# A change to a kernel

A Trainium2 kernel in raw Bass. Each change is traced through the code before it is run; then its result is given, and at the end why.

## The inputs

From the reference program:

~~~python
kernel_name = 'mk_adaln_d1_jaxref_r4_8b40f5'
~~~

The reference program's inputs, by name, type and shape:

~~~text
L0_attn_x: float32 [4, 1024, 256]
L0_attn_Wq: float32 [256, 256]
L0_attn_bq: float32 [256]
L0_attn_Wk: float32 [256, 256]
L0_attn_bk: float32 [256]
L0_attn_Wv: float32 [256, 256]
L0_attn_bv: float32 [256]
L0_ffn_gate_w: float32 [256, 8]
L0_ffn_dense_1_w: float32 [8, 1024, 256]
L0_ffn_dense_1_b: float32 [8, 1024]
L0_ffn_dense_2_w: float32 [8, 256, 512]
L0_ffn_dense_2_b: float32 [8, 256]
L0_c: float32 [4, 256]
L0_wmod: float32 [256, 1536]
~~~

## The kernel

This version passes the check below. Parts that the changes do not touch are left out, as marked.

~~~python
import math
from contextlib import ExitStack
import numpy as np
import concourse.bass as bass
from concourse import mybir
ALU = mybir.AluOpType
ACT = mybir.ActivationFunctionType
F32 = mybir.dt.float32
BF16 = mybir.dt.bfloat16
FP16 = mybir.dt.float16
I32 = mybir.dt.int32
U32 = mybir.dt.uint32
AX_X = mybir.AxisListType.X
P = 128
BATCH, SEQ, D = 4, 1024, 256
TOKENS = BATCH * SEQ
KD = D // P
EXPERTS, HID = 8, 512
KF = HID // P
TOP_K = 2
BLK = 512
NBLK = TOKENS // BLK
TPB = BLK // P
TILES = TOKENS // P
PAIRS = TOKENS * TOP_K
PCOLS = PAIRS // P
SUB = 2
MT = SUB * P
MOE_TILES = PAIRS // MT + EXPERTS - 1
SLOT_COLS = SUB * MOE_TILES
EPS_UNIT, EPS_LN = 1e-8, 1e-5
ALPHA, LIMIT = 1.702, 9.0
KEY, VAL, QRY = 0, 1, 2
SX, SW, SH = 8.0, 64.0, 16.0
SUP = SX * SW
GLU_TOP = LIMIT / (1.0 + math.exp(-ALPHA * LIMIT))
QUAD = MOE_TILES // 4
TE = 4 * (QUAD + 2)
HI, LO = 0, 1
SPLIT = ((HI, HI), (LO, HI), (HI, LO))
WCH = 1024
RE, IM = 0, 1
def psum_plan():
    items = []
    for t in range(-1, NBLK + 2):
        if t + 1 < NBLK:
            items += [("z", t + 1, i) for i in range(6)] + [("ny", t + 1, 0)]
        if 0 <= t < NBLK:
            items.append(("pre", t, 0))
        if t >= 2:
            items.append(("gate", t - 2, 0))
        if 0 <= t < NBLK:
            items.append(("row", t, 0))
    return {item: n for n, item in enumerate(items)}, items
def adaln_moe_kernel(nc, x, wqkv, bqkv, gate_w, w1, b1, w2, b2, c_t, wmod, dft, idft, ident, tri, iota, out):
    place, order = psum_plan()
    ROT = 4
    x_scratch = nc.dram_tensor("x_scratch", (TOKENS, D), F32).ap()
    h_scratch = nc.dram_tensor("h_scratch", (TOKENS, 2 * D), FP16).ap()
    y_scratch = nc.dram_tensor("y_scratch", (PAIRS, D), F32).ap()
    x_blk = x.rearrange("(t j p) d -> t p j d", p=P, j=TPB)
    xs_blk = x_scratch.rearrange("(t j p) d -> t p j d", p=P, j=TPB)
# ... lines 63 to 65 left out
    with ExitStack() as ctx:
        def sb(name, shape, dt=F32):
            return ctx.enter_context(nc.sbuf_tensor(name, shape, dt))
        def sem(name):
            return ctx.enter_context(nc.semaphore(name))
        def sems(name, n):
            return [sem(f"{name}{i}") for i in range(n)]
        w1_sb = sb("w1_sb", [P, 2, EXPERTS * KD * 2 * HID], FP16)
        w_stage = sb("w_stage", [P, 2, WCH])
        ident_sb = sb("ident_sb", [P, P])
        ident_h = sb("ident_h", [P, P], FP16)
        gb_bc = sb("gb_bc", [P, BATCH, D])
        gates = sb("gates", [P, TILES, EXPERTS])
        REGION = 33296
        region = sb("region", [P, REGION])
        cursor = [0]
        def carve(n):
            cursor[0] += n
            assert cursor[0] <= REGION, cursor
            return region[:, cursor[0] - n:cursor[0]]
        XS = 4
# ... lines 87 to 101 left out
        x2 = carve(TPB * D).rearrange("p (j d) -> p j d", j=TPB)
        h2_parts = carve(TPB * D).bitcast(FP16).rearrange("p (j a d) -> p j a d", j=TPB, a=2)
        mod_bc = carve(BATCH * 3 * D).rearrange("p (b m d) -> p b m d", b=BATCH, m=3)
        NF = 2 * P + 1
        w_spec = carve(3 * KD * NF).rearrange("p (c k f) -> p c k f", c=3, k=KD)
        idft_sb = carve(2 * D).rearrange("p (r d) -> p r d", r=2)
        idft_ga = carve(2 * 2 * D).rearrange("p (s r d) -> p s r d", s=2, r=2)
        gate_h = carve(KD * EXPERTS).bitcast(FP16).rearrange("p (a k e) -> p a k e", a=2, k=KD)
        tri_sb = carve(2 * P).rearrange("p (a n) -> p a n", a=2)
        bias_f = carve(9)
# ... lines 112 to 124 left out
        mod_tmp = s_flat[:, 0:BATCH * D].rearrange("p (b d) -> p b d", b=BATCH)
        wraw = m_flat[:, 0:3 * KD * D].rearrange("p (c k d) -> p c k d", c=3, k=KD)
        silu_rep = p_flat[:, 0:KD * BATCH * P].rearrange("p (k b m) -> p k b m", k=KD, b=BATCH)
        dft_sb = uk[:, :, :].rearrange("p r n -> p (r n)")[:, 0:KD * NF].rearrange("p (k f) -> p k f", k=KD)
        alt_rep = den[:, 0:P]
        bq_sb = rec[:, 0:KD * 3].rearrange("p (k c) -> p k c", k=KD)
        c_sb = rec[:, 16:16 + KD * BATCH].rearrange("p (k b) -> p k b", k=KD)
        c_sig = rec[:, 32:32 + KD * BATCH].rearrange("p (k b) -> p k b", k=KD)
        c_silu = rec[:, 48:48 + KD * BATCH].rearrange("p (k b) -> p k b", k=KD)
        gate_sb = rec[:, 64:64 + KD * EXPERTS].rearrange("p (k e) -> p k e", k=KD)
        cursor[0] = 0
        w2_sb = carve(EXPERTS * KF * D).bitcast(FP16).rearrange("p (a n) -> p a n", a=2)
        b1_t = carve(EXPERTS * 2 * KF).rearrange("p (e a q) -> p e a q", e=EXPERTS, a=2)
        b2_bc = carve(EXPERTS * D)
        xg = carve(4 * SUB * D).bitcast(FP16).rearrange("p (s u d) -> p s u d", s=4, u=SUB)
        xg_t = carve(2 * SUB * D).bitcast(FP16).rearrange("p (s n) -> p s n", s=2)
        gs = carve(SUB * HID).rearrange("p (f n) -> p f n", f=KF)
        vv = carve(2 * SUB * HID).rearrange("p (s f n) -> p s f n", s=2, f=KF)
        hid = carve(2 * SUB * HID).bitcast(FP16).rearrange("p (s a f n) -> p s a f n", s=2, a=2, f=KF)
        y_sb = w_stage[:, 1, 0:2 * SUB * D].rearrange("p (s u d) -> p s u d", s=2, u=SUB)
        gather_idx = carve(SLOT_COLS).bitcast(I32)
        scatter_idx = carve(SLOT_COLS).bitcast(I32)
        te_word = carve(QUAD + 1).bitcast(I32)
        cursor[0] = max(cursor[0], NBLK * TOP_K * TPB * D)
        pair_w = carve(PCOLS).rearrange("p (k t) -> p k t", k=TOP_K)
        x2_lo = cursor[0]
        GRP = 8
        d_x = carve(TILES * D).rearrange("p (t j d) -> p t j d", t=NBLK, j=TPB)
        cursor[0] = x2_lo
        best = carve(TILES * 8).rearrange("p (t e) -> p t e", e=8)
        best_i = carve(TILES * 8).bitcast(U32).rearrange("p (t e) -> p t e", e=8)
# ... lines 156 to 167 left out
        lo_hot = carve(2 * GRP * P).rearrange("p (s c n) -> p s c n", s=2, c=GRP)
        hi_hot = carve(2 * GRP * SLOT_COLS).rearrange("p (s c n) -> p s c n", s=2, c=GRP)
        pair_no = carve(PCOLS)
        te_cmp = carve(TE * EXPERTS).rearrange("p (i e) -> p i e", e=EXPERTS)
        perm = carve(3 * SLOT_COLS).rearrange("p (a i) -> p a i", a=3)
        tile_e = carve(TE)
        words = carve(QUAD + 1)
        strict_f = carve(P)
        iota_all = carve(P + 1)
# ... lines 177 to 180 left out
        ps = ctx.enter_context(nc.psum_tensor("ps", [P, 8, 512], F32))
        TP, OUT, ROT0 = 0, 2, 4
        def rot(item):
            return ps[:, ROT0 + place[item] % ROT, :]
        const_in, wmod_in, wraw_in, w1_in, w2_in, bias_in = (sem(n) for n in (
            "const_in", "wmod_in", "wraw_in", "w1_in", "w2_in", "bias_in"))
        x_in = sems("x_in", XS)
        x2_out, h2_out = sem("x2_out"), sem("h2_out")
        (sig_done, silu_done, rep_done, pe_setup, act_setup, mod_mm, mod_copied, mod_ready, ga_ready,
# ... lines 190 to 193 left out
         ln2_agg, ln2_var, ln2_std, ln2_rstd, h2_mid, h2_ready, tp2_done, h2t_ready, gate_mm, gate_ready) = (
            sem(n) for n in (
                "sig_done silu_done rep_done pe_setup act_setup mod_mm mod_copied mod_ready ga_ready "
                "ln1_stats ln1_agg ln1_var ln1_std ln1_rstd n_ready tp_done ht_ready z_mm z_ready sq_ready "
                "mag_ready root_ready eps_ready den_ready all_ready rec_ready rkv_ready rq_ready uk_ready "
                "prod_ready scan_ready uq_ready x1_ready g_ready nymm ny_read ny_absd ny_rec ny_unitd ny_kvd "
                "pre_mm tot_read ny_sum ny_done row_mm row_ready idft_done x2_ready ln2_stats "
                "ln2_agg ln2_var ln2_std ln2_rstd h2_mid h2_ready tp2_done h2t_ready gate_mm gate_ready").split())
        (route, cast_done, rank_mm, w_exp, hi_made, perm_mm, tiles_ready, w_sub) = (
            sem(n) for n in "route cast_done rank_mm w_exp hi_made perm_mm tiles_ready w_sub".split())
        w_in = sems("w_in", 2)
        iota_in = sem("iota_in")
        w_scaled, w_hi, w_lo, gate_split, h2_hi, h2_lo, hid_hi, x2_in = (sem(n) for n in (
            "w_scaled w_hi w_lo gate_split h2_hi h2_lo hid_hi x2_in").split())
        gathered = sems("gathered", 4)
        scattered = sems("scattered", 2)
        (xg_tp, xgt_ready, up_g, up_v, gs_ready, gs_clip, v_ready, h_ready, hid_ready, down_done,
         y_ready, b1_ready) = (sem(n) for n in (
            "xg_tp xgt_ready up_g up_v gs_ready gs_clip v_ready h_ready hid_ready down_done "
            "y_ready b1_ready").split())
        d_in, d_out = sems("d_in", NBLK), sem("d_out")
        d_w1, d_w2, d_gb, d_ready = (sem(n) for n in "d_w1 d_w2 d_gb d_ready".split())
        block = ctx.enter_context(nc.Block())
        def bank_free(e, item):
            n = place[item] - ROT
            if n >= 0:
                kind, t, i = order[n]
                s, v = {"z": (z_ready, 6 * t + i + 1), "ny": (ny_read, t + 1), "pre": (ny_sum, 2 * t + 2),
                        "gate": (gate_ready, t + 1), "row": (row_ready, t + 1)}[kind]
                e.wait_ge(s, v)
        W1_CHUNKS = EXPERTS * KD * 2 * HID // WCH
        W_CHUNKS = W1_CHUNKS + EXPERTS * KF * D // WCH
        def load_weights(sp, n):
            if n >= 2:
                sp.wait_ge(w_hi, n - 1)
                sp.wait_ge(w_lo, n - 1)
            src = w1[:, n * WCH:(n + 1) * WCH] if n < W1_CHUNKS else w2[:, (n - W1_CHUNKS) * WCH:
                                                                         (n - W1_CHUNKS + 1) * WCH]
            sp.dma_start(w_stage[:, n % 2, :], src).then_inc(w_in[n % 2], 16)
        def parts_of(n):
            if n < W1_CHUNKS:
                return [w1_sb[:, a, n * WCH:(n + 1) * WCH] for a in (HI, LO)]
            return [w2_sb[:, a, (n - W1_CHUNKS) * WCH:(n - W1_CHUNKS + 1) * WCH] for a in (HI, LO)]
        @block.sync
        def _(sp):
# ... lines 239 to 252 left out
            for t in range(NBLK):
                sp.wait_ge(x2_ready, t + 1)
                sp.dma_start(xs_blk[t], x2).then_inc(x2_out, 16)
                if t + XS < NBLK:
                    sp.dma_start(x_sb[:, (t + XS) % XS], x_blk[t + XS]).then_inc(x_in[t % XS], 16)
                for n in (2 * t + 2, 2 * t + 3):
                    load_weights(sp, n)
                sp.wait_ge(h2_lo, t + 1)
                sp.dma_start(hs_blk[t], h2_parts.rearrange("p j a d -> p j (a d)")).then_inc(h2_out, 16)
            sp.wait_ge(gate_ready, NBLK)
            sp.wait_ge(x2_out, 16 * NBLK)
            sp.wait_ge(h2_out, 16 * NBLK)
            sp.wait_ge(tp2_done, KD * NBLK)
            sp.wait_ge(idft_done, NBLK)
            sp.dma_start(iota_all, iota).then_inc(iota_in, 16)
            for e in range(EXPERTS):
                if 2 * NBLK + 2 + e < W_CHUNKS:
                    load_weights(sp, 2 * NBLK + 2 + e)
            sp.dma_start(b1_t.rearrange("p e a q -> p (e a q)"), b1).then_inc(bias_in, 16)
            sp.dma_start(b2_bc, b2.partition_broadcast(P)).then_inc(bias_in, 16)
            sp.wait_ge(tiles_ready, 4)
            for t in range(NBLK):
                sp.wait_ge(y_ready, SLOT_COLS // NBLK * t + 1)
                sp.dma_start(d_x[:, t], xs_blk[t]).then_inc(x2_in, 16)
            sp.wait_ge(y_ready, SLOT_COLS)
            for i in range(2):
                sp.wait_ge(scattered[i], 16 * SUB * ((MOE_TILES + 1 - i) // 2))
            for t in range(NBLK):
                for k in range(TOP_K):
                    sp.dma_start(d_y[:, t, k], y_blk[k, t]).then_inc(d_in[t], 16)
            for t in range(NBLK):
                sp.wait_ge(d_ready, t + 1)
                sp.dma_start(out_blk[t], d_x[:, t]).then_inc(d_out, 16)
            sp.wait_ge(d_out, 16 * NBLK)
        @block.tensor
        def _(pe):
            def transform_weights():
                pe.wait_ge(const_in, 128)
                pe.wait_ge(wraw_in, 16)
                for c in range(3):
                    for kd in range(KD):
                        for ke in range(KD):
                            mm = pe.matmul(ps[:, c * KD + kd, 0:NF], wraw[:, c, ke, kd * P:(kd + 1) * P],
                                           dft_sb[:, ke, :], start=(ke == 0), stop=(ke == KD - 1))
                        mm.then_inc(pe_setup, 1)
                for r in range(3):
                    for ke in range(KD):
                        lhs = dft_sb[:, ke, r * P:(r + 1) * P] if r < 2 else alt_rep
                        mm = pe.matmul(ps[:, 6, 3 * r:3 * r + 3], lhs, bq_sb[:, ke, :],
                                       start=(ke == 0), stop=(ke == KD - 1))
                mm.then_inc(pe_setup, 1)
                pe.wait_ge(wmod_in, 16)
                pe.wait_ge(silu_done, 1)
                for w in range(2):
                    for kd in range(KD):
                        for ke in range(KD):
                            at = w * D + kd * P
                            mm = pe.matmul(ps[:, 7, (w * KD + kd) * BATCH:(w * KD + kd + 1) * BATCH],
                                           wmod_sb[:, ke, at:at + P], c_silu[:, ke, :],
                                           start=(ke == 0), stop=(ke == KD - 1))
                mm.then_inc(pe_setup, 1)
            def broadcast_modulation():
                pe.wait_ge(rep_done, 1)
                for b in range(BATCH):
                    for half in range(2):
                        n = 2 * b + half
                        pe.wait_ge(act_setup, n + 1)
                        for ke in range(KD):
                            mm = pe.matmul(ps[:, n, :], silu_rep[:, ke, b, :],
                                           wmod_sb[:, ke, (2 + 2 * half) * D:(4 + 2 * half) * D],
                                           start=(ke == 0), stop=(ke == KD - 1))
                        mm.then_inc(mod_mm, 1)
                pe.wait_ge(mod_copied, 2 * BATCH)
            def transpose_rows(src, t, done):
                for k in range(KD):
                    for j in range(TPB):
                        mm = pe.transpose(ps[:, TP + k, j * P:(j + 1) * P], src[:, j, k * P:(k + 1) * P],
                                          ident_sb[:])
                    mm.then_inc(done, 1)
            def project(t):
                pe.wait_ge(n_ready, TPB * (t + 1))
# ... lines 334 to 339 left out
                for i in range(6):
                    c, r = i // 2, i % 2
                    bank_free(pe, ("z", t, i))
                    for k in range(KD):
                        mm = pe.matmul(rot(("z", t, i)), w_spec[:, c, k, r * P:(r + 1) * P], h_t[:, k, :],
                                       start=(k == 0), stop=(k == KD - 1))
                    mm.then_inc(z_mm, 1)
                bank_free(pe, ("ny", t, 0))
                for j in range(TPB):
                    for k in range(KD):
                        mm = pe.matmul(rot(("ny", t, 0))[:, 3 * j:3 * j + 3], h_t[:, k, j * P:(j + 1) * P],
                                       w_spec[:, :, k, 2 * P], start=(k == 0), stop=(k == KD - 1))
                mm.then_inc(nymm, 1)
            def nyquist_sums(t):
                pe.wait_ge(ny_kvd, t + 1)
                bank_free(pe, ("pre", t, 0))
                pe.matmul(rot(("pre", t, 0))[:, 0:TPB], tri_sb[:, 0, :], ny_kv, start=True, stop=True)
                pe.matmul(rot(("pre", t, 0))[:, TPB:2 * TPB], tri_sb[:, 1, :], ny_kv, start=True,
                          stop=True).then_inc(pre_mm, 1)
            def gate_rows(t):
                pe.wait_ge(h2_lo, t + 1)
                pe.wait_ge(ht_ready, KD * min(t + 4, NBLK))
                for k in range(KD):
                    bank = ps[:, TP + k, :].bitcast(FP16)
                    for a in (HI, LO):
                        for j in range(TPB):
                            mm = pe.transpose(bank[:, a * BLK + j * P:a * BLK + (j + 1) * P],
                                              h2_parts[:, j, a, k * P:(k + 1) * P], ident_h[:])
                    mm.then_inc(tp2_done, 1)
            def gate(t):
                pe.wait_ge(h2t_ready, KD * (t + 1))
                bank_free(pe, ("gate", t, 0))
                for j in range(TPB):
                    n = 0
                    for k in range(KD):
                        cols = h_t[:, k, :].bitcast(FP16)
                        for xa, wa in SPLIT:
                            mm = pe.matmul(rot(("gate", t, 0))[:, j * EXPERTS:(j + 1) * EXPERTS],
                                           cols[:, xa * BLK + j * P:xa * BLK + (j + 1) * P], gate_h[:, wa, k, :],
                                           start=(n == 0), stop=(n == 3 * KD - 1))
                            n += 1
                mm.then_inc(gate_mm, 1)
            def nyquist_row(t):
                pe.wait_ge(ny_done, t + 1)
                bank_free(pe, ("row", t, 0))
                for j in range(TPB):
                    mm = pe.transpose(rot(("row", t, 0))[0:1, j * P:(j + 1) * P], ny_g[:, j:j + 1], ident_sb[:])
                mm.then_inc(row_mm, 1)
            def inverse(t):
                pe.wait_ge(row_ready, t + 1)
                pe.wait_ge(g_ready, 2 * (t + 1))
                pe.wait_ge(ga_ready, t // 2 + 1)
                if t >= 1:
                    pe.wait_ge(x2_ready, t)
                for j in range(TPB):
                    for r in range(2):
                        mm = pe.matmul(ps[:, OUT + j // 2, (j % 2) * D:(j % 2 + 1) * D],
                                       prod[:, 0, r, j * P:(j + 1) * P], idft_ga[:, (t // 2) % 2, r, :],
                                       start=(r == 0), stop=(r == 1))
                mm.then_inc(idft_done, 1)
            transform_weights()
            broadcast_modulation()
# ... lines 402 to 406 left out
                if 0 <= t < NBLK:
                    nyquist_sums(t)
                if t >= 2:
                    gate(t - 2)
                if 0 <= t < NBLK:
                    nyquist_row(t)
                    inverse(t)
            pe.wait_ge(cast_done, 1)
            pe.matmul(ps[:, 0, :], tri_b[:, 0, :], onehot_b, start=True, stop=True)
            pe.matmul(ps[:, 1, :], tri_b[:, 1, :], onehot_b, start=True, stop=True).then_inc(rank_mm, 1)
            for c in range(PCOLS):
                g = c // GRP % 2
                pe.wait_ge(hi_made, c + 1)
                pe.matmul(ps[:, 2, 0:SLOT_COLS], lo_hot[:, g, c % GRP, :], hi_hot[:, g, c % GRP, :],
                          start=(c == 0), stop=(c == PCOLS - 1)).then_inc(perm_mm, 1)
            XT, YB, GV = 0, 2, 4
            def rows_in(wait, s, q):
                pe.wait_ge(gathered[q], wait)
                for c in range(2 * KD):
                    for u in range(SUB):
                        mm = pe.transpose(ps[:, XT + s, :].bitcast(FP16)[:, c * MT + u * P:c * MT + (u + 1) * P],
                                          xg[:, q, u, c * P:(c + 1) * P], ident_h[:])
                mm.then_inc(xg_tp, 1)
            def up(t, s, e):
                pe.wait_ge(xgt_ready, t + 1)
                for half in range(2):
                    for a, freed, done in ((0, gs_ready, up_g), (1, v_ready, up_v)):
                        if not isinstance(t, int) or t >= 1:
                            pe.wait_ge(freed, 2 * t + half - 1)
                        for f in (2 * half, 2 * half + 1):
                            n = 0
                            for k in range(KD):
                                for wa in (HI, LO):
                                    w = w1_sb[:, wa, bass.ds(e * (KD * 2 * HID) + (k * 2 + a) * HID + f * P, P)]
                                    for xa in (HI, LO)[:2 - wa]:
                                        mm = pe.matmul(ps[:, GV + 2 * half + a, (f % 2) * MT:(f % 2 + 1) * MT], w,
                                                       xg_t[:, s, (xa * KD + k) * MT:(xa * KD + k + 1) * MT],
                                                       start=(n == 0), stop=(n == 3 * KD - 1))
                                        n += 1
                        mm.then_inc(done, 1)
            def down(t, s, e):
                pe.wait_ge(hid_ready, t + 1)
                if not isinstance(t, int) or t >= 2:
                    pe.wait_ge(y_ready, SUB * (t - 1))
                for u in range(SUB):
                    n = 0
                    for k in range(KF):
                        for wa in (HI, LO):
                            w = w2_sb[:, wa, bass.ds(e * (KF * D) + k * D, D)]
                            for xa in (HI, LO)[:2 - wa]:
                                mm = pe.matmul(ps[:, YB + s, u * D:(u + 1) * D], hid[:, s, xa, k, u * P:(u + 1) * P], w,
                                               start=(n == 0), stop=(n == 3 * KF - 1))
                                n += 1
                mm.then_inc(down_done, 1)
            def experts(n):
                word = pe.value_load(te_word[0:1, bass.ds(n, 1)], min_val=0, max_val=0x77777)
                return [word >> (4 * m) & 7 for m in range(5)]
            def four_turns(n):
                e = experts(n)
                for m in range(4):
                    t = 4 * n + m
                    up(t + 1, (m + 1) % 2, e[m + 1])
                    rows_in(16 * SUB * (n + 1 + (m + 2) // 4), m % 2, (m + 2) % 4)
                    down(t, m % 2, e[m])
            pe.wait_ge(w_hi, W_CHUNKS)
            pe.wait_ge(w_lo, W_CHUNKS)
            pe.wait_ge(tiles_ready, 4)
            rows_in(16 * SUB, 0, 0)
            rows_in(16 * SUB, 1, 1)
            e = experts(0)
            up(0, 0, e[0])
            four_turns(0)
            with pe.Fori(1, QUAD) as n:
                four_turns(n)
            e = experts(QUAD)
            t = 4 * QUAD
            up(t + 1, 1, e[1])
            rows_in(16 * SUB * (QUAD + 1), 0, 2)
            down(t, 0, e[0])
            up(t + 2, 0, e[2])
            down(t + 1, 1, e[1])
            down(t + 2, 0, e[2])
        @block.scalar
        def _(act):
            act.wait_ge(const_in, 128)
            nc.scalar.activation(c_sig, c_sb, ACT.Sigmoid).then_inc(sig_done, 1)
            for n in range(6):
                act.wait_ge(pe_setup, n + 1)
                nc.scalar.activation(w_spec[:, n // KD, n % KD, :], ps[:, n, 0:NF], ACT.Copy).then_inc(act_setup, 1)
            act.wait_ge(pe_setup, 7)
            nc.scalar.activation(bias_f, ps[:, 6, 0:9], ACT.Copy).then_inc(act_setup, 1)
            act.wait_ge(pe_setup, 8)
            nc.scalar.activation(sca_t.rearrange("p w k b -> p (w k b)"), ps[:, 7, 0:4 * BATCH],
                                 ACT.Copy).then_inc(act_setup, 1)
            for b in range(BATCH):
                act.wait_ge(mod_mm, 2 * b + 1)
                nc.scalar.activation(mod_bc[:, b, 0:2, :], ps[:, 2 * b, :].rearrange("p (m d) -> p m d", m=2),
                                     ACT.Copy).then_inc(mod_copied, 1)
                act.wait_ge(mod_mm, 2 * b + 2)
                nc.scalar.activation(mod_bc[:, b, 2, :], ps[:, 2 * b + 1, 0:D], ACT.Copy)
                nc.scalar.activation(gb_bc[:, b, :], ps[:, 2 * b + 1, D:2 * D], ACT.Copy).then_inc(mod_copied, 1)
            def project(t):
                act.wait_ge(ln1_var, t + 1)
                nc.scalar.activation(rstd[:, t % 2, :], rstd[:, t % 2, :], ACT.Sqrt).then_inc(ln1_std, 1)
            def spectra(t):
# ... lines 512 to 514 left out
                for k in range(KD):
                    act.wait_ge(tp_done, KD * t + k + 1)
                    if k == 0 and t >= 1:
                        act.wait_ge(nymm, t)
                    if k == 0 and t >= 4:
                        act.wait_ge(gate_mm, t - 3)
                    nc.scalar.activation(h_t[:, k, :], ps[:, TP + k, :], ACT.Identity,
                                         bias=sca_t[:, 0, k, b:b + 1],
                                         scale=sca_t[:, 1, k, b:b + 1]).then_inc(ht_ready, 1)
            def evacuate(t):
                if t >= 2:
                    act.wait_ge(uq_ready, t - 1)
                    act.wait_ge(prod_ready, 2 * (t - 1))
                for i in range(6):
                    c, r = i // 2, i % 2
                    act.wait_ge(z_mm, 6 * t + i + 1)
                    nc.scalar.activation(z[:, t % 2, c, r, :], rot(("z", t, i)), ACT.Identity,
                                         bias=bias_f[:, 3 * r + c:3 * r + c + 1]).then_inc(z_ready, 1)
            def squares(t):
                if t >= 1:
                    act.wait_ge(mag_ready, t)
                for c in range(3):
                    act.wait_ge(z_ready, 6 * t + 2 * c + 2)
                    nc.scalar.activation(sq[:, c], z[:, t % 2, c], ACT.Square).then_inc(sq_ready, 1)
            def std2(t):
                act.wait_ge(ln2_var, t + 1)
                nc.scalar.activation(rstd[:, 2, :], rstd[:, 2, :], ACT.Sqrt).then_inc(ln2_std, 1)
            def roots(t):
                act.wait_ge(mag_ready, t + 1)
                nc.scalar.activation(mag[:, t % 2], mag[:, t % 2], ACT.Sqrt).then_inc(root_ready, 1)
            def gate_rows(t):
                for k in range(KD):
                    act.wait_ge(tp2_done, KD * t + k + 1)
                    if k == 0:
                        act.wait_ge(nymm, min(t + 4, NBLK))
                    nc.scalar.activation(h_t[:, k, :].bitcast(FP16), ps[:, TP + k, :].bitcast(FP16),
                                         ACT.Copy).then_inc(h2t_ready, 1)
            def gate(t):
                act.wait_ge(gate_mm, t + 1)
                nc.scalar.activation(gates[:, t * TPB:(t + 1) * TPB, :],
                                     rot(("gate", t, 0))[:, 0:TPB * EXPERTS].rearrange("p (j e) -> p j e", j=TPB),
                                     ACT.Copy, scale=1.0 / (SX * SW)).then_inc(gate_ready, 1)
            def split_rows(t):
                act.wait_ge(h2_ready, TPB * (t + 1))
                if t >= 1:
                    act.wait_ge(h2_out, 16 * t)
                    act.wait_ge(tp2_done, KD * t)
                nc.scalar.activation(h2_parts[:, :, HI, :], x2, ACT.Copy).then_inc(h2_hi, 1)
            def split_weights(n):
                act.wait_ge(w_in[n % 2], 16 * (n // 2 + 1))
                nc.scalar.activation(w_stage[:, n % 2, :], w_stage[:, n % 2, :], ACT.Copy,
                                     scale=SW).then_inc(w_scaled, 1)
                act.wait_ge(w_scaled, n + 1)
                nc.scalar.activation(parts_of(n)[HI], w_stage[:, n % 2, :], ACT.Copy).then_inc(w_hi, 1)
            def nyquist_row(t):
                act.wait_ge(row_mm, t + 1)
                act.wait_ge(g_ready, 2 * (t + 1))
                nc.scalar.activation(prod[0:1, 0, IM, :], rot(("row", t, 0))[0:1, :], ACT.Copy).then_inc(row_ready, 1)
            project(0)
            project(1)
            for t in range(-1, NBLK + 2):
# ... lines 576 to 586 left out
                if 1 <= t <= NBLK:
                    std2(t - 1)
                if t >= 0 and t + 2 < NBLK:
                    project(t + 2)
                if 0 <= t < NBLK:
                    split_weights(2 * t)
                    split_weights(2 * t + 1)
                if t + 1 < NBLK:
                    roots(t + 1)
                if 1 <= t <= NBLK:
                    split_rows(t - 1)
            for n in range(2 * NBLK, W_CHUNKS):
                split_weights(n)
            act.wait_ge(w_sub, 1)
            nc.scalar.activation(pw_tmp[:, 1, :], pw_tmp[:, 0, :], ACT.Exp).then_inc(w_exp, 1)
            def rows_in(t, s):
                act.wait_ge(xg_tp, t + 1)
                if not isinstance(t, int) or t >= 2:
                    act.wait_ge(up_v, 2 * (t - 1))
                nc.scalar.activation(xg_t[:, s, :], ps[:, s, :].bitcast(FP16), ACT.Copy).then_inc(xgt_ready, 1)
            def gate_half(t, e):
                for half in range(2):
                    act.wait_ge(up_g, 2 * t + half + 1)
                    if half == 0 and (not isinstance(t, int) or t >= 1):
                        act.wait_ge(h_ready, t)
                    for f in range(2):
                        ins = nc.scalar.activation(gs[:, 2 * half + f, :], ps[:, 4 + 2 * half, f * MT:(f + 1) * MT],
                                                   ACT.Gelu_apprx_sigmoid, scale=1.0 / SUP,
                                                   bias=b1_t[:, bass.ds(e, 1), 0, 2 * half + f])
                    ins.then_inc(gs_ready, 1)
            def high(t, s):
                act.wait_ge(h_ready, t + 1)
                if not isinstance(t, int) or t >= 2:
                    act.wait_ge(down_done, t - 1)
                nc.scalar.activation(hid[:, s, HI], vv[:, s], ACT.Copy, scale=SH / SUP).then_inc(hid_hi, 1)
            def experts(n):
                word = act.value_load(te_word[0:1, bass.ds(n, 1)], min_val=0, max_val=0x77777)
                return [word >> (4 * m) & 7 for m in range(5)]
            def four_turns(n):
                e = experts(n)
                for m in range(4):
                    t = 4 * n + m
                    gate_half(t + 1, e[m + 1])
                    rows_in(t + 2, m % 2)
                    high(t + 1, (m + 1) % 2)
            act.wait_ge(tiles_ready, 4)
            act.wait_ge(bias_in, 16 * 2)
            rows_in(0, 0)
            rows_in(1, 1)
            e = experts(0)
            gate_half(0, e[0])
            high(0, 0)
            four_turns(0)
            with act.Fori(1, QUAD) as n:
                four_turns(n)
            e = experts(QUAD)
            t = 4 * QUAD
            gate_half(t + 1, e[1])
            rows_in(t + 2, 0)
            high(t + 1, 1)
            gate_half(t + 2, e[2])
            high(t + 2, 0)
            for t in range(NBLK):
                act.wait_ge(d_in[t], 16 * TOP_K)
                for j in range(TPB):
                    nc.scalar.activation(d_y[:, t, 0, j, :], d_y[:, t, 0, j, :], ACT.Copy,
                                         scale=pair_w[:, 0, t * TPB + j:t * TPB + j + 1]).then_inc(d_w1, 1)
        @block.vector
        def _(dve):
            V = nc.vector
            dve.wait_ge(sig_done, 1)
            V.tensor_tensor(c_silu, c_sb, c_sig, ALU.mult).then_inc(silu_done, 1)
            dve.wait_ge(silu_done, 1)
            V.tensor_copy(silu_rep, c_silu.unsqueeze(3).to_broadcast([P, KD, BATCH, P])).then_inc(rep_done, 1)
            V.tensor_copy(ident_h[:], ident_sb[:]).then_inc(gate_split, 1)
            V.tensor_scalar(gate_sb, gate_sb, SW, None, ALU.mult).then_inc(gate_split, 1)
            dve.wait_ge(gate_split, 2)
# ... lines 664 to 668 left out
            def clamp_gain(g, n):
                V.tensor_scalar(mod_tmp, g, 0.0, 2.0, ALU.is_ge, ALU.mult).then_inc(mod_ready, 1)
                dve.wait_ge(mod_ready, n + 1)
                V.scalar_tensor_tensor(out=g, in0=g, scalar=-1.0, in1=g, op0=ALU.mult,
                                       op1=ALU.max).then_inc(mod_ready, 1)
                dve.wait_ge(mod_ready, n + 2)
                V.tensor_scalar(g, g, 0.25, None, ALU.max).then_inc(mod_ready, 1)
                dve.wait_ge(mod_ready, n + 3)
                V.scalar_tensor_tensor(out=g, in0=mod_tmp, scalar=-1.0, in1=g, op0=ALU.add,
                                       op1=ALU.mult).then_inc(mod_ready, 1)
                dve.wait_ge(mod_ready, n + 4)
            def modulation():
                dve.wait_ge(mod_copied, 2 * BATCH)
                clamp_gain(mod_bc[:, :, 0, :], 1)
                clamp_gain(gb_bc[:, :, :], 5)
                V.tensor_scalar(mod_bc[:, :, 2, :], mod_bc[:, :, 2, :], 1.0, SX, ALU.add, ALU.mult).then_inc(mod_ready, 1)
                V.tensor_scalar(mod_bc[:, :, 1, :], mod_bc[:, :, 1, :], SX, None, ALU.mult).then_inc(mod_ready, 1)
            def moments(src, w, t, s_stats, s_agg, s_var, mvt, sd):
                for j in range(TPB):
                    V.bn_stats(stats[:, w, j, :], src[:, j, :]).then_inc(s_stats, 1)
                dve.wait_ge(s_stats, TPB * (t + 1))
                for j in range(TPB):
                    V.bn_aggr(mvt[:, j, :], stats[:, w, j, :]).then_inc(s_agg, 1)
                dve.wait_ge(s_agg, TPB * (t + 1))
                V.tensor_scalar(sd, mvt[:, :, 1], EPS_LN, None, ALU.add).then_inc(s_var, 1)
            def ln1_moments(t):
                dve.wait_ge(x_in[t % XS], 16 * (t // XS + 1))
                moments(x_sb[:, t % XS], 0, t, ln1_stats, ln1_agg, ln1_var, mv1[:, t % 2], rstd[:, t % 2, :])
            def ln1_rows(t):
                dve.wait_ge(ln1_std, t + 1)
                V.reciprocal(rstd[:, t % 2, :], rstd[:, t % 2, :]).then_inc(ln1_rstd, 1)
                dve.wait_ge(ln1_rstd, t + 1)
                if t >= 1:
                    dve.wait_ge(tp_done, KD * t)
                for j in range(TPB):
                    V.tensor_scalar(n_sb[:, j, :], x_sb[:, t % XS, j, :], mv1[:, t % 2, j, 0:1],
                                    rstd[:, t % 2, j:j + 1], ALU.subtract, ALU.mult).then_inc(n_ready, 1)
# ... lines 706 to 768 left out
            def unbind(t):
                dve.wait_ge(x1_ready, 2 * (t + 1))
                V.tensor_tensor(prod[:, 0, RE, :], prod[:, 0, RE, :], prod[:, 1, IM, :], ALU.add).then_inc(g_ready, 1)
                V.tensor_tensor(prod[:, 0, IM, :], prod[:, 1, RE, :], prod[:, 0, IM, :], ALU.subtract).then_inc(g_ready, 1)
            def residual(t):
                dve.wait_ge(idft_done, t + 1)
                if t >= 1:
                    dve.wait_ge(h2_lo, t)
                V.tensor_tensor(x2, ps[:, OUT:OUT + 2, :].rearrange("p a (j d) -> p (a j) d", d=D),
                                x_sb[:, t % XS], ALU.add).then_inc(x2_ready, 1)
                dve.wait_ge(x2_ready, t + 1)
                moments(x2, 1, t, ln2_stats, ln2_agg, ln2_var, mv[:, 1], rstd[:, 2, :])
# ... lines 781 to 817 left out
            def step(ins):
                steps[0] += 1
                ins.then_inc(route, 1)
                dve.wait_ge(route, steps[0])
# ... lines 822 to 907 left out
            def hidden(t, s, e):
                for half in range(2):
                    dve.wait_ge(up_v, 2 * t + half + 1)
                    for f in range(2):
                        ins = V.tensor_scalar(vv[:, s, 2 * half + f, :], ps[:, 5 + 2 * half, f * MT:(f + 1) * MT],
                                              b1_t[:, bass.ds(e, 1), 1, 2 * half + f], (LIMIT + 1.0) * SUP,
                                              ALU.add, ALU.min)
                    ins.then_inc(v_ready, 1)
                dve.wait_ge(gs_ready, 2 * t + 2)
                V.tensor_scalar(gs, gs, GLU_TOP, None, ALU.min).then_inc(gs_clip, 1)
                dve.wait_ge(gs_clip, t + 1)
                dve.wait_ge(v_ready, 2 * t + 2)
                V.scalar_tensor_tensor(out=vv[:, s], in0=vv[:, s], scalar=(1.0 - LIMIT) * SUP, in1=gs,
                                       op0=ALU.max, op1=ALU.mult).then_inc(h_ready, 1)
            def low(t, s):
                dve.wait_ge(hid_hi, t + 1)
                V.scalar_tensor_tensor(out=hid[:, s, LO], in0=vv[:, s], scalar=SH / SUP, in1=hid[:, s, HI],
                                       op0=ALU.mult, op1=ALU.subtract).then_inc(hid_ready, 1)
            def rows_out(t, s, e, free):
                if free is not None:
                    dve.wait_ge(scattered[s], free)
                dve.wait_ge(down_done, t + 1)
                for u in range(SUB):
                    V.scalar_tensor_tensor(out=y_sb[:, s, u, :], in0=ps[:, 2 + s, u * D:(u + 1) * D],
                                           scalar=1.0 / (SH * SW), in1=b2_bc[:, bass.ds(e * D, D)],
                                           op0=ALU.mult, op1=ALU.add).then_inc(y_ready, 1)
            def experts(n):
                word = dve.value_load(te_word[0:1, bass.ds(n, 1)], min_val=0, max_val=0x77777)
                return [word >> (4 * m) & 7 for m in range(5)]
            def turn(t, s, e_up, e_down, free):
                hidden(t + 1, 1 - s, e_up)
                rows_out(t, s, e_down, free)
                low(t + 1, 1 - s)
            def four_turns(n, first=False):
                e = experts(n)
                for m in range(4):
                    t = 4 * n + m
                    turn(t, m % 2, e[m + 1], e[m], None if first and m < 2 else 16 * SUB * (2 * n + m // 2))
# ... lines 946 to 953 left out
            for m in range(2):
                turn(t + m, m, e[m + 1], e[m], 16 * SUB * ((t + m) // 2))
            rows_out(t + 2, 0, e[2], 16 * SUB * ((t + 2) // 2))
            for t in range(NBLK):
                for j in range(TPB):
# ... lines 959 to 967 left out
                if t == 0:
                    dve.wait_ge(x2_in, 16 * NBLK)
                V.tensor_tensor(d_x[:, t], d_y[:, t, 0], d_x[:, t], ALU.add).then_inc(d_ready, 1)
        @block.gpsimd
        def _(pool):
            G = nc.gpsimd
            def low_weights(n):
                pool.wait_ge(w_hi, n + 1)
                hi, lo = parts_of(n)
                G.tensor_tensor(lo, w_stage[:, n % 2, :], hi, ALU.subtract).then_inc(w_lo, 1)
            def magnitudes(t):
                pool.wait_ge(sq_ready, 3 * (t + 1))
                G.tensor_tensor(mag[:, t % 2], sq[:, :, RE, :], sq[:, :, IM, :], ALU.add).then_inc(mag_ready, 1)
            def low_rows(t):
                pool.wait_ge(h2_hi, t + 1)
                G.tensor_tensor(h2_parts[:, :, LO, :], x2, h2_parts[:, :, HI, :], ALU.subtract).then_inc(h2_lo, 1)
            magnitudes(0)
            pool.wait_ge(mod_ready, 11)
            for t in range(NBLK):
                s, b = t % 2, t // 2
                if s == 0:
                    if b >= 2:
                        pool.wait_ge(idft_done, 2 * (b - 1))
                    for r in range(2):
                        ins = G.tensor_tensor(idft_ga[:, b % 2, r, :], idft_sb[:, r, :], mod_bc[:, b, 0, :], ALU.mult)
                    ins.then_inc(ga_ready, 1)
                pool.wait_ge(rq_ready, t + 1)
                for r in range(2):
                    ins = G.tensor_tensor(z[:, s, QRY, r, :], z[:, s, QRY, r, :], mag[:, s, QRY, :], ALU.mult)
                ins.then_inc(uq_ready, 1)
                pool.wait_ge(uq_ready, t + 1)
                pool.wait_ge(scan_ready, 2 * (t + 1))
                for a in range(2):
                    for r in range(2):
                        ins = G.tensor_tensor(prod[:, a, r, :], s_run[:, s, a, :], z[:, s, QRY, r, :], ALU.mult)
                    ins.then_inc(x1_ready, 1)
                if t + 1 < NBLK:
                    magnitudes(t + 1)
                low_weights(2 * t)
                low_weights(2 * t + 1)
                if t >= 1:
                    low_rows(t - 1)
            low_rows(NBLK - 1)
            for n in range(2 * NBLK, W_CHUNKS):
                low_weights(n)
            def gather(t):
                if t >= 4:
                    pool.wait_ge(xg_tp, t - 3)
                for u in range(SUB):
                    at = SUB * t + u
                    G.indirect_dma_start(out=xg[:, t % 4, u, :], out_offset=None, in_=h_scratch,
                                         in_offset=bass.IndirectOffsetOnAxis(ap=gather_idx[:, at:at + 1], axis=0)
                                         ).then_inc(gathered[t % 4], 16)
            def scatter(t):
                for u in range(SUB):
                    at = SUB * t + u
                    pool.wait_ge(y_ready, at + 1)
                    G.indirect_dma_start(out=y_scratch,
                                         out_offset=bass.IndirectOffsetOnAxis(ap=scatter_idx[:, at:at + 1], axis=0),
                                         in_=y_sb[:, t % 2, u, :], in_offset=None, bounds_check=PAIRS - 1,
                                         oob_is_err=False).then_inc(scattered[t % 2], 16)
            LEAD = 4
            pool.wait_ge(tiles_ready, 4)
            for t in range(LEAD):
                gather(t)
            for t in range(MOE_TILES):
                scatter(t)
                if t + LEAD < MOE_TILES:
                    gather(t + LEAD)
def constants():
# ... lines 1038 to 1054 left out
def kernel(L0_attn_x, L0_attn_Wq, L0_attn_bq, L0_attn_Wk, L0_attn_bk, L0_attn_Wv, L0_attn_bv, L0_ffn_gate_w,
           L0_ffn_dense_1_w, L0_ffn_dense_1_b, L0_ffn_dense_2_w, L0_ffn_dense_2_b, L0_c, L0_wmod):
    import concourse.bacc as bacc
    from concourse.bass_utils import run_bass_kernel_spmd
    def rows(a):
        a = np.asarray(a)
        return a.reshape(-1, P, a.shape[-1]).transpose(1, 0, 2)
    w1 = np.asarray(L0_ffn_dense_1_w).reshape(EXPERTS, HID, 2, KD, P)
    w2 = np.asarray(L0_ffn_dense_2_w).reshape(EXPERTS, D, KF, P)
    arrays = {
        "x": np.asarray(L0_attn_x).reshape(TOKENS, D),
        "wqkv": np.stack([rows(w) for w in (L0_attn_Wk, L0_attn_Wv, L0_attn_Wq)], axis=1),
        "bqkv": np.stack([np.asarray(b).reshape(KD, P).T for b in (L0_attn_bk, L0_attn_bv, L0_attn_bq)], axis=2),
        "gate_w": rows(L0_ffn_gate_w),
        "w1": w1.transpose(4, 0, 3, 2, 1).reshape(P, -1),
        "b1": np.asarray(L0_ffn_dense_1_b).reshape(EXPERTS, KF, P, 2).transpose(2, 0, 3, 1).reshape(P, -1),
        "w2": w2.transpose(3, 0, 2, 1).reshape(P, -1),
        "b2": np.asarray(L0_ffn_dense_2_b).reshape(-1),
        "c_t": rows(np.asarray(L0_c).T),
        "wmod": rows(L0_wmod),
        **constants(),
# ... lines 1076 to 1078 left out
    for name, a in arrays.items():
        a = np.ascontiguousarray(a)
        feed[f"in_{name}"] = a
        args[name] = nc.dram_tensor(f"in_{name}", a.shape, mybir.dt.from_np(a.dtype), kind="ExternalInput").ap()
    out = nc.dram_tensor("out_rows", (TOKENS, D), F32, kind="ExternalOutput").ap()
# ... lines 1084 to 1087 left out
~~~

## The check

Each version is built for the chip and then run in the instruction-level simulator with its race detector on. The run must end, and the outputs must be finite and agree with the reference within bounds. A version can fail by a data race, a semaphore race, a deadlock, NaN or inf, wrong values, a read of memory that it has not written, or a refusal by the build. The simulator fills memory that was never written with NaN and refuses most reads of bytes that still belong to an earlier tile. The race detector takes semaphore waits and drains, with what follows from them, as order. Queue order serves between TensorE's matmuls and transposes, except in the row-tile case below; on another engine it does not order a compute instruction's write after an earlier compute instruction's read, whatever the distance. It also counts as data races, when nothing orders them, two engines on one PSUM bank and 32-partition quadrant, reads included; two matmuls from different row tiles of one tiling mode into one bank and quadrant; and two Pool instructions in which different Q7 cores both read or both write the same 16 partitions, the cores being counted from each operand's start partition. A wait on an engine's compute instruction covers its earlier compute instructions. Most reads of SBUF or PSUM bytes last written under another tensor's name are refused, padding included.

## Change 1, to the kernel above

~~~diff
--- before.py
+++ after.py
@@ -137,7 +137,7 @@
         b1_t = carve(EXPERTS * 2 * KF).rearrange("p (e a q) -> p e a q", e=EXPERTS, a=2)
         b2_bc = carve(EXPERTS * D)
         xg = carve(4 * SUB * D).bitcast(FP16).rearrange("p (s u d) -> p s u d", s=4, u=SUB)
-        xg_t = carve(2 * SUB * D).bitcast(FP16).rearrange("p (s n) -> p s n", s=2)
+        xg_t = carve(2 * SUB * D).bitcast(FP16).rearrange("p (s c n) -> p s c n", s=2, c=2 * KD)
         gs = carve(SUB * HID).rearrange("p (f n) -> p f n", f=KF)
         vv = carve(2 * SUB * HID).rearrange("p (s f n) -> p s f n", s=2, f=KF)
         hid = carve(2 * SUB * HID).bitcast(FP16).rearrange("p (s a f n) -> p s a f n", s=2, a=2, f=KF)
@@ -207,9 +207,9 @@
             "w_scaled w_hi w_lo gate_split h2_hi h2_lo hid_hi x2_in").split())
         gathered = sems("gathered", 4)
         scattered = sems("scattered", 2)
-        (xg_tp, xgt_ready, up_g, up_v, gs_ready, gs_clip, v_ready, h_ready, hid_ready, down_done,
+        (xgt_ready, up_g, up_v, gs_ready, gs_clip, v_ready, h_ready, hid_ready, down_done,
          y_ready, b1_ready) = (sem(n) for n in (
-            "xg_tp xgt_ready up_g up_v gs_ready gs_clip v_ready h_ready hid_ready down_done "
+            "xgt_ready up_g up_v gs_ready gs_clip v_ready h_ready hid_ready down_done "
             "y_ready b1_ready").split())
         d_in, d_out = sems("d_in", NBLK), sem("d_out")
         d_w1, d_w2, d_gb, d_ready = (sem(n) for n in "d_w1 d_w2 d_gb d_ready".split())
@@ -271,9 +271,16 @@
             sp.dma_start(b1_t.rearrange("p e a q -> p (e a q)"), b1).then_inc(bias_in, 16)
             sp.dma_start(b2_bc, b2.partition_broadcast(P)).then_inc(bias_in, 16)
             sp.wait_ge(tiles_ready, 4)
-            for t in range(NBLK):
-                sp.wait_ge(y_ready, SLOT_COLS // NBLK * t + 1)
-                sp.dma_start(d_x[:, t], xs_blk[t]).then_inc(x2_in, 16)
+            def columns(t):
+                sp.wait_ge(gathered[t % 4], 16 * SUB * (t // 4 + 1))
+                if t >= 2:
+                    sp.wait_ge(up_v, 2 * (t - 1))
+                for u in range(SUB):
+                    sp.dma_start_transpose(xg_t[:, t % 2, :, u * P:(u + 1) * P], xg[:, t % 4, u, :]).then_inc(xgt_ready, 16)
+            for t in range(MOE_TILES):
+                columns(t)
+                if t % 4 == 3 and t < 4 * NBLK:
+                    sp.dma_start(d_x[:, t // 4], xs_blk[t // 4]).then_inc(x2_in, 16)
             sp.wait_ge(y_ready, SLOT_COLS)
             for i in range(2):
                 sp.wait_ge(scattered[i], 16 * SUB * ((MOE_TILES + 1 - i) // 2))
@@ -419,16 +426,9 @@
                 pe.wait_ge(hi_made, c + 1)
                 pe.matmul(ps[:, 2, 0:SLOT_COLS], lo_hot[:, g, c % GRP, :], hi_hot[:, g, c % GRP, :],
                           start=(c == 0), stop=(c == PCOLS - 1)).then_inc(perm_mm, 1)
-            XT, YB, GV = 0, 2, 4
-            def rows_in(wait, s, q):
-                pe.wait_ge(gathered[q], wait)
-                for c in range(2 * KD):
-                    for u in range(SUB):
-                        mm = pe.transpose(ps[:, XT + s, :].bitcast(FP16)[:, c * MT + u * P:c * MT + (u + 1) * P],
-                                          xg[:, q, u, c * P:(c + 1) * P], ident_h[:])
-                mm.then_inc(xg_tp, 1)
+            YB, GV = 2, 4
             def up(t, s, e):
-                pe.wait_ge(xgt_ready, t + 1)
+                pe.wait_ge(xgt_ready, 16 * SUB * (t + 1))
                 for half in range(2):
                     for a, freed, done in ((0, gs_ready, up_g), (1, v_ready, up_v)):
                         if not isinstance(t, int) or t >= 1:
@@ -440,7 +440,7 @@
                                     w = w1_sb[:, wa, bass.ds(e * (KD * 2 * HID) + (k * 2 + a) * HID + f * P, P)]
                                     for xa in (HI, LO)[:2 - wa]:
                                         mm = pe.matmul(ps[:, GV + 2 * half + a, (f % 2) * MT:(f % 2 + 1) * MT], w,
-                                                       xg_t[:, s, (xa * KD + k) * MT:(xa * KD + k + 1) * MT],
+                                                       xg_t[:, s, xa * KD + k, :],
                                                        start=(n == 0), stop=(n == 3 * KD - 1))
                                         n += 1
                         mm.then_inc(done, 1)
@@ -466,13 +466,10 @@
                 for m in range(4):
                     t = 4 * n + m
                     up(t + 1, (m + 1) % 2, e[m + 1])
-                    rows_in(16 * SUB * (n + 1 + (m + 2) // 4), m % 2, (m + 2) % 4)
                     down(t, m % 2, e[m])
             pe.wait_ge(w_hi, W_CHUNKS)
             pe.wait_ge(w_lo, W_CHUNKS)
             pe.wait_ge(tiles_ready, 4)
-            rows_in(16 * SUB, 0, 0)
-            rows_in(16 * SUB, 1, 1)
             e = experts(0)
             up(0, 0, e[0])
             four_turns(0)
@@ -481,7 +478,6 @@
             e = experts(QUAD)
             t = 4 * QUAD
             up(t + 1, 1, e[1])
-            rows_in(16 * SUB * (QUAD + 1), 0, 2)
             down(t, 0, e[0])
             up(t + 2, 0, e[2])
             down(t + 1, 1, e[1])
@@ -599,11 +595,6 @@
                 split_weights(n)
             act.wait_ge(w_sub, 1)
             nc.scalar.activation(pw_tmp[:, 1, :], pw_tmp[:, 0, :], ACT.Exp).then_inc(w_exp, 1)
-            def rows_in(t, s):
-                act.wait_ge(xg_tp, t + 1)
-                if not isinstance(t, int) or t >= 2:
-                    act.wait_ge(up_v, 2 * (t - 1))
-                nc.scalar.activation(xg_t[:, s, :], ps[:, s, :].bitcast(FP16), ACT.Copy).then_inc(xgt_ready, 1)
             def gate_half(t, e):
                 for half in range(2):
                     act.wait_ge(up_g, 2 * t + half + 1)
@@ -627,12 +618,9 @@
                 for m in range(4):
                     t = 4 * n + m
                     gate_half(t + 1, e[m + 1])
-                    rows_in(t + 2, m % 2)
                     high(t + 1, (m + 1) % 2)
             act.wait_ge(tiles_ready, 4)
             act.wait_ge(bias_in, 16 * 2)
-            rows_in(0, 0)
-            rows_in(1, 1)
             e = experts(0)
             gate_half(0, e[0])
             high(0, 0)
@@ -642,7 +630,6 @@
             e = experts(QUAD)
             t = 4 * QUAD
             gate_half(t + 1, e[1])
-            rows_in(t + 2, 0)
             high(t + 1, 1)
             gate_half(t + 2, e[2])
             high(t + 2, 0)
@@ -1012,7 +999,7 @@
                 low_weights(n)
             def gather(t):
                 if t >= 4:
-                    pool.wait_ge(xg_tp, t - 3)
+                    pool.wait_ge(xgt_ready, 16 * SUB * (t - 3))
                 for u in range(SUB):
                     at = SUB * t + u
                     G.indirect_dma_start(out=xg[:, t % 4, u, :], out_offset=None, in_=h_scratch,
~~~

### Trace

1. The hunks, in order.
 - `xg_t` is viewed as `p s c n` with s=2, c=4; the carve is unchanged.
 - Semaphore `xg_tp` is removed; `xgt_ready` stays a single semaphore.
 - SP: the `d_x` loads lose their `y_ready` waits and move into a 39-trip loop. Each trip runs `columns(t)`: waits on `gathered` and `up_v`, then two `dma_start_transpose` from `xg` to `xg_t`, each adding 16 to `xgt_ready`.
 - PE: `rows_in` and its `gathered` waits go; `up` waits for `16 * SUB * (t + 1)` and indexes `xg_t[:, s, xa * KD + k, :]`.
 - PE calls to `rows_in` in the prologue, turns and tail go.
 - ACT: `rows_in` goes, with its `xg_tp` and `up_v` waits and its writes of `xg_t`.
 - Pool: `gather` waits on `xgt_ready` at `16 * SUB * (t - 3)` instead of `xg_tp`.

2. Shapes. The carve is 2*2*256 = 1024 fp32, or 2048 fp16 = 2 x 4 x 256. Each source `xg[:, q, u, :]` is 128 x 512 fp16; each destination is 128 x 4 x 128. Source column block c of 128 becomes destination plane c with the tokens of half u. The old offset `(xa * KD + k) * MT` is the new plane `xa * KD + k`, so the matmul operand covers the same bytes, and the moving width stays 256.

3. Is the transpose legal? It is issued from SP, is 2-byte, goes to SBUF, has 128 partitions and no accumulate. Plane strides are 512 bytes and the half offset is 256 bytes; the fp32 word offset of `xg_t` is 8192+64+2048+2048 = 12352, which times 4 is divisible by 32. The Trainium skill's DMA page asks for exactly these conditions. Whether the builder takes a three-dimensional destination is not shown by the printed code; no printed line refuses it.

4. Are two transposing streams in flight? All transposes come from SP. Pool's indirect gathers carry no transpose, so there is only one transposing stream.

5. Trip counts. MOE_TILES = 8192/256 + 7 = 39, QUAD = 9. PE tiles run 0..38 with 36, 37, 38 in the tail. SP loads `d_x` at t = 3, 7, ..., 31, which is eight loads, and `x2_in` reaches 128 as DVE requires. The final count of `xgt_ready` is 39*32 = 1248, equal to what `up(38)` needs.

6. Can moving `d_x` overwrite routing data still in use? `d_x` overlays `best`, `lo_hot` and similar. The first load follows `columns(3)`, which waits `up_v >= 4`, so `up(1)` finished. `up(1)` waited on `v_ready` and `gs_ready`, so DVE reached `hidden` and ACT reached `gate_half`, both after routing on their engines. PE's permutation matmuls precede `up`. The ordering by `up_v` covers these.

7. Is `xg_t` overwritten before its readers finish? For t = 2 the wait is `up_v >= 2`: both halves of `up(0)`. For t = 20 it is 38, both halves of `up(18)`. For t = 38 it is 74, `up(36)`. `up_v` sits on the last matmul of each half, and PE matmuls complete in order, so the buffer's readers are finished. This line closes the write side.

8. Is a tile's gather complete before its transpose? `gathered[t % 4]` counts 32 per tile; t = 6 waits for 64 on `gathered[2]`. `gather(6)` is issued only behind a wait intended to follow `columns(2)`, so per-slot counting is sound if that wait means what it says. PE no longer needs `gathered` because it reads only `xg_t`.

9. Deadlock. `columns(t)` needs `gather(t)`, which follows `scatter(t-4)` and so `y_ready` of tile t-4, plus `up(t-2)`. `rows_out(t-4)` needs `down(t-4)`, and DVE's turn first needs `up(t-3)`, fed by `columns(t-3)` earlier on SP. At the end, `y_ready` 78 follows all 39 turns. There is no cycle.

10. What do the `xgt_ready` waits prove? Formerly each increment was one ACT instruction, in order on one engine. Now `columns(0)` issues two DMAs and `columns(1)` two more. Between them SP waits only `sp.wait_ge(gathered[t % 4], ...)`, because `if t >= 2` skips the `up_v` wait. Nothing waits on `xgt_ready` on SP. Hence four DMAs, total increment 64, may be in flight.
 `up(0)` waits for 32. The DMA page of the Trainium skill says that a DMA's engines finish independently, each adding its own share, that completion is not FIFO per issuing engine, and that two DMAs in flight on one semaphore can satisfy an earlier threshold. A mixture such as 12+12 from tile 0 and 4+4 from tile 1 makes 32.

11. Does any line later restore the order? For t = 2, `up_v >= 2` proves only that `up(0)` passed, whose own wait is for 32; `columns(1)` may still be in flight beside `columns(2)`. In the middle, `columns(20)` waits for `up(18)`, which waited for 32*19 = 608; `columns(19)` can still be outstanding. At the end, `up(37)` waits 1216 while both `columns(37)` and `columns(38)` may be adding, since `columns(38)` needs only `up(36)`. Only `up(38)`'s 1248 is the whole total. The same holds for `gather(4)`: it waits 32, which `columns(1)` can help to meet.

12. Other shared counters for contrast: `x2_in`, `d_in` and `bias_in` are waited at totals, `h2_out` has one DMA outstanding at its exact-step waits, and `gathered` and `scattered` are split by slot. The suspicion about `xgt_ready` therefore stands and is not a quirk of detection.

13. Weighing. The first wait able to expose the fault is `up(0)` or `gather(4)` at 32, with both tile 0's and tile 1's transposes eligible. The consequence includes unordered reads of `xg_t` by PE and overwriting of `xg` by the gather, but the primary fault is a threshold that different DMA increments can meet. Since no schedule orders those DMAs, a semaphore race is the forecast ahead of a plain data race; a build refusal of the three-dimensional transpose is the smaller remaining possibility.

Verdict before the run: it fails with a semaphore race (chance of passing: 6 in 100).

### Result

The version failed with a semaphore race.

~~~text
SemaphoreRace: PE (I-1410) waits for semaphore $196 xgt_ready >= 32, which can be met by SP (I-180) (incremented it to 16), SP (I-181) (incremented it to 32) and also by SP (I-183) (incremented it to 48), SP (I-184) (incremented it to 64): on hardware the wait may pass after either.
~~~

## Trying a fix

Step 10 holds: `up(0)` is PE I-1410, waiting for 32; SP I-180 and I-181 are `columns(0)`, SP I-183 and I-184 `columns(1)`. A count per `xg_t` slot supplies identity, because `columns(t + 2)` already waits for `up(t)`; `gather` needs the same split.

~~~diff
--- before.py
+++ after.py
@@ -208,7 +208,8 @@
         gathered = sems("gathered", 4)
         scattered = sems("scattered", 2)
-        (xgt_ready, up_g, up_v, gs_ready, gs_clip, v_ready, h_ready, hid_ready, down_done,
+        xgt_ready = sems("xgt_ready", 2)
+        (up_g, up_v, gs_ready, gs_clip, v_ready, h_ready, hid_ready, down_done,
          y_ready, b1_ready) = (sem(n) for n in (
-            "xgt_ready up_g up_v gs_ready gs_clip v_ready h_ready hid_ready down_done "
+            "up_g up_v gs_ready gs_clip v_ready h_ready hid_ready down_done "
             "y_ready b1_ready").split())
         d_in, d_out = sems("d_in", NBLK), sem("d_out")
@@ -277,5 +278,6 @@
                     sp.wait_ge(up_v, 2 * (t - 1))
                 for u in range(SUB):
-                    sp.dma_start_transpose(xg_t[:, t % 2, :, u * P:(u + 1) * P], xg[:, t % 4, u, :]).then_inc(xgt_ready, 16)
+                    sp.dma_start_transpose(xg_t[:, t % 2, :, u * P:(u + 1) * P],
+                                           xg[:, t % 4, u, :]).then_inc(xgt_ready[t % 2], 16)
             for t in range(MOE_TILES):
                 columns(t)
@@ -429,5 +431,5 @@
             YB, GV = 2, 4
             def up(t, s, e):
-                pe.wait_ge(xgt_ready, 16 * SUB * (t + 1))
+                pe.wait_ge(xgt_ready[s], 8 * SUB * (t - s + 2))
                 for half in range(2):
                     for a, freed, done in ((0, gs_ready, up_g), (1, v_ready, up_v)):
@@ -1000,5 +1002,5 @@
             def gather(t):
                 if t >= 4:
-                    pool.wait_ge(xgt_ready, 16 * SUB * (t - 3))
+                    pool.wait_ge(xgt_ready[t % 2], 16 * SUB * ((t - 4) // 2 + 1))
                 for u in range(SUB):
                     at = SUB * t + u
~~~

Each slot's next transposes follow `up_v`, hence PE's full wait on that slot, so no foreign increment can fill a threshold. The even slot ends at 640 and the odd at 608, matching `up(38)` and `up(37)`. With `xg_tp` gone, the semaphore total equals the original. The loop's count needs no division. What remains is the three-dimensional transpose's layout and the earlier `d_x` loads over routing tiles, a moderate risk that the first fault may have hidden. Chance of passing: 80 in 100.

The patched version passed the check.

The pass confirms that one count per slot ends the semaphore race, that 640 and 608 suit the last waits, and that the kept transpose calls and early `d_x` loads satisfy the check; the patched version was not run on a chip. It cures the fault, adds no wait and gives up no part of the change. The hunk for `gather` was not tested alone.

## Why change 1 failed

The rule is in the message and in the Trainium skill's DMA page: engines finish independently, and two DMAs in flight on one semaphore can fill an earlier count. Before the change, ACT raised `xgt_ready` by one per tile, in order on one engine, so a count named its tile.

By that page a chip would be harmed too: PE could read partly stale `xg_t`, and `gather(4)` could overwrite `xg` still being read. Not run on a chip.

The trace in hindsight. Step 10 decided it, and step 11 rightly carried the same doubt to `gather(4)` and the last trips.

Step 3 left open whether the builder takes the three-dimensional destination; the failing version was built and ran, and the patched version keeps that call and passes, so the doubt is settled. Step 6's overlay rested partly on left-out routing lines; the patched version keeps those `d_x` loads.

To carry over. When a compute engine's in-order increments are replaced by DMA completions, check each later DMA on the same semaphore: its increment must be ordered after the earlier wait, or after the increments which that wait counts. If neither holds, one remedy is a semaphore per buffer slot, provided that the reuse of a slot is itself ordered in one of these two ways, as `up_v` orders it here.
